# A change to a kernel

A Trainium2 kernel in raw Bass. Each change is traced through the code before it is run; then its result is given, and at the end why.

## The inputs

From the reference program:

~~~python
kernel_name = 'mk_adaln_ffn_d1_seqx_r2_c5e9a0'
~~~

The reference program's inputs, by name, type and shape:

~~~text
x: float32 [8, 512, 2048]
itok_B_6_15: int32 [8]
L0_cond_base_weight: float32 [2048, 2048]
L0_cond_base_bias: float32 [2048]
L0_cond_lora_A_w: float32 [32, 16, 2048]
L0_cond_lora_B_w: float32 [32, 2048, 16]
L0_ffn_Wq: float32 [64, 2048]
L0_ffn_Wr: float32 [48, 64]
L0_ffn_aux_keys: float32 [512, 64]
L0_ffn_aux_values: float32 [512, 2048]
L0_ffn_Wvd: float32 [128, 2048]
L0_ffn_Wvu: float32 [2048, 128]
L0_ffn_Wu1: float32 [512, 2048]
L0_ffn_bu1: float32 [512]
L0_ffn_Wu2: float32 [1, 512]
L0_ffn_bu2: float32 [1]
L0_ffn_gate_w1: float32 []
L0_ffn_gate_bias: float32 []
L0_ffn_log_rel: float32 [512]
~~~

## The kernel

This version passes the check below. Parts that the changes do not touch are left out, as marked.

~~~python
import concourse.bass as bass
from concourse import mybir
from contextlib import ExitStack
P = 128
D = 2048
KT = D // P
NB = 8
S = 512
TT = S // P
RANK = 16
KL = 6 * RANK
BOT = 64
# ... lines 13 to 18 left out
HT = KT // 2
WT = HT * P
NPAIR = NB // 2
NPROD = 7
PAIR = NPROD * HT
TILES = NPAIR * PAIR
NX = 12
NXR = 8
NW = 3
NWR = 3
# ... lines 29 to 31 left out
M1, M2, M6, M7, M4, M5, M3 = range(NPROD)
# ... lines 33 to 53 left out
):
# ... lines 55 to 59 left out
    ADD, SUB, MULT = ALU.add, ALU.subtract, ALU.mult
    a7_dram = nc.dram_tensor("a7_dram", (TT, P, SLOTS), f32, kind="Internal").ap()
    r_dram = nc.dram_tensor("r_dram", (KT, P, 2, S), f32, kind="Internal").ap()
    h_dram = nc.dram_tensor("h_dram", (NB, KT, P, S), f32, kind="Internal").ap()
    s2_dram = nc.dram_tensor("s2_dram", (HT, P, S), f32, kind="Internal").ap()
    t_dram = nc.dram_tensor("t_dram", (3, HT, P, WT), f32, kind="Internal").ap()
    T1, T3, T4 = range(3)
    ctx = ExitStack()
    with ctx:
        def sem(name):
            return ctx.enter_context(nc.semaphore(name))
        def wait(eng, semaphore, value):
            if value > 0:
                eng.wait_ge(semaphore, value)
        place = [(nc.sbuf_base + 63) // 64 * 64]
# ... lines 75 to 81 left out
        def sb(name, shape, dt=f32):
            here = place[0]
            place[0] += size(shape)
            return at(here, name, shape, dt)
        def region(n):
            here = place[0]
            place[0] += n
# ... lines 89 to 96 left out
        at_wraw = region(NWR * 4 * K)
# ... lines 98 to 120 left out
        norm_t = sb("norm_t", [P, NB, TT])
        rowsum = sb("rowsum", [P, 1])
        inv_t = sb("inv_t", [P, 1])
        sg = sb("sg", [P, TT])
        un = sb("un", [P, TT])
        gt = sb("gt", [P, 2, TT])
        keep = sb("keep", [P, TT])
        carrier = sb("carrier", [P, 1])
        xop = at(at_xop, "xop", [P, NX, 2, S], f32r)
        u_t = at(at_u, "u_t", [P, HT, S])
        v_t = at(at_v, "v_t", [P, HT, S])
        wsp = at(at_wsp, "wsp", [P, NW, 2, WT], f32r)
        wraw = at(at_wraw, "wraw", [P, NWR, WT])
        xraw = at(at_xraw, "xraw", [P, NXR, S])
# ... lines 135 to 140 stand in the diff
        b_sp = at(at_lora + 4 * K, "b_sp", [KL, 2, S], f32r)
        ax1 = at(at_lora + 8 * K, "ax1", [KL, S], f32r)
        ax2 = at(at_lora + 10 * K, "ax2", [KL, S], f32r)
        v_sp = at(at_t, "v_sp", [P, 2, TT, VB], f32r)
        g_a = at(at_t + 4 * K, "g_a", [P, SLOTS], f32r)
        g_b = at(at_t + 6 * K, "g_b", [P, SLOTS], f32r)
        k_a = at(at_t + 8 * K, "k_a", [P, SLOTS], f32r)
        k_b = at(at_t + 10 * K, "k_b", [P, SLOTS], f32r)
        wvd_sb = at(at_t + 12 * K, "wvd_sb", [P, KT, VB])
        values_in = at(at_t + 20 * K, "values_in", [P, 2, SLOTS])
        vw_sb = at(at_t + 24 * K, "vw_sb", [P, SLOTS])
        keys_sb = at(at_t + 26 * K, "keys_sb", [BOT, SLOTS])
        rk_sb = at(at_t + 28 * K, "rk_sb", [RDIM, SLOTS])
        fac = at(at_t + 30 * K, "fac", [P, SLOTS])
# ... lines 155 to 183 left out
        bank = [ctx.enter_context(nc.psum_tensor(f"bank{i}", [P, 512], f32)) for i in range(8)]
        main_ps = bank[0:NBANK]
        lora_ps, stat_bank, set_a, set_b = bank[4:8]
        stat_ps = stat_bank[:, 0:2 * TT]
        u_ps = bank[0:4]
        aux_bank, wz_ps, q_ps, s_ps = bank[4:8]
        learned_ps = wz_ps[:, 2 * P:2 * P + TT]
        mean_ps = wz_ps[:, 2 * P + 8:2 * P + 9]
        consts = sem("consts")
        ids_in = sem("ids_in")
        small_in = sem("small_in")
        w_in = [sem(f"w_in{i}") for i in range(NWR)]
        xr_in = [sem(f"xr_in{i}") for i in range(NXR)]
        t_moved = [sem(f"t_moved{i}") for i in range(HT)]
# ... lines 198 to 204 stand in the diff
        s3_ready = sem("s3_ready")
        s4_ready = sem("s4_ready")
        s2_out = [sem(f"s2_out{i}") for i in range(HT)]
        wh_ready = sem("wh_ready")
        wl_ready = sem("wl_ready")
        xh_ready = sem("xh_ready")
        xl_ready = sem("xl_ready")
        x_used = sem("x_used")
        main_done = sem("main_done")
        m1_kept = sem("m1_kept")
        u_ready = sem("u_ready")
        v_ready = sem("v_ready")
        u4_ready = sem("u4_ready")
# ... lines 218 to 276 left out
        rsum_ready = sem("rsum_ready")
        wgt_ready = sem("wgt_ready")
        wt_done = sem("wt_done")
        wth_ready = sem("wth_ready")
        wtl_ready = sem("wtl_ready")
        z_done = sem("z_done")
        zh_ready = sem("zh_ready")
        zl_ready = sem("zl_ready")
        aux_done = sem("aux_done")
        r_ready = sem("r_ready")
        out_ready = sem("out_ready")
        step_out = [sem(f"step_out{i}") for i in range(4)]
        r67_in = [sem(f"r67_in{i}") for i in range(4)]
# ... lines 290 to 296 stand in the diff
        last7_ready = sem("last7_ready")
        last_out = sem("last_out")
        SEL_STEPS = 2
        MSK_STEPS = 2
        GATE_STEPS = 8
        def tile_of(g):
            return g // PAIR, g // HT % NPROD, g % HT
        def h_index(p, q, o):
            return (p * 4 + H_PRODUCTS.index(q)) * HT + o
        def h_place(p, q, o):
            return {M2: (2 * p, o), M4: (2 * p + 1, o), M5: (2 * p + 1, HT + o), M3: (2 * p, HT + o)}[q]
        def x_index(p, q, k):
            return (p * NPROD + q) * HT + k
        def x_hi(i):
            return xop[:, i % NX, 0, :]
# ... lines 312 to 323 stand in the diff
                continue
            early = p == 0 and q == M7
            entries.append((g - 3 if early else g - 2, 0, "tile", g))
        second = [("wu", j) for j in range(6)] + [("wq", 0), ("wu", 6), ("wu", 7), ("wvu", 0), ("wvu", 1)]
        entries += [(TILES - HT + i, 2, kind, j) for i, (kind, j) in enumerate(second)]
        entries.sort(key=lambda e: (e[0], e[1], e[3]))
        W_PLACE = {(kind, g): n for n, (_, _, kind, g) in enumerate(entries)}
        def w_raw(kind, g):
            return wraw[:, W_PLACE[kind, g] % NWR, :]
        def wait_w(eng, kind, g):
            n = W_PLACE[kind, g]
# ... lines 335 to 350 stand in the diff
        FIRST_X = (("x12", 1), ("a21", 0), ("a21", 1), ("a21", 3), ("x12", 4), ("x12", 4), ("x12", 6), ("a21", 7))
        for p in range(NPAIR):
            if p > 0:
                x_entries += [("x12", p, k) for k in range(HT)]
            x_entries += [("x22s", p, k) for k in range(HT)]
            x_entries += [("x22", p, k) for k in range(HT)]
            for k in range(HT):
                x_entries += [("b21", p, k), ("x22b", p, k)]
            for k in range(HT):
                x_entries += [("x12s", p, k), ("s2", p, k)]
            if p < NPAIR - 1:
                for k in range(HT):
                    x_entries += [("x11", p + 1, k), ("a21", p + 1, k)]
        X_PLACE = {e: n for n, e in enumerate(x_entries)}
        OPERAND = {"x11": M1, "x12": M2, "x22s": M6, "x22": M4, "x22b": M5, "x12s": M3}
        SOURCE = {M1: "x11", M2: "x12", M6: "x22s", M4: "x22", M5: "x22b", M3: "x12s"}
        def x_raw(name, p, k):
            return xraw[:, X_PLACE[name, p, k] % NXR, :]
        def wait_x(eng, name, p, k):
            n = X_PLACE[name, p, k]
            eng.wait_ge(xr_in[n % NXR], 16 * (n // NXR + 1))
        def wait_x_used(eng, i):
            n, k = i // HT, i % HT
            if k == HT - 1:
                eng.wait_ge(main_done, (n + 1) * HT)
            else:
                eng.wait_ge(x_used, n * (HT - 1) + k + 1)
        def prepared(p, q):
            return (p, q + 1) if q < M3 else (p + 1, M1)
        B_SPLIT = {(M1, 5): 0, (M2, 2): 1, (M7, 6): 2, (M4, 2): 3, (M4, 6): 4, (M5, 2): 5, (M5, 6): 6, (M3, 2): 7}
# ... lines 381 to 385 left out
        STATS_AT = {(M3, 3): 0, (M1, 3): -1}
# ... lines 387 to 390 left out
        def stats_at(p, q, o):
            seg = 2 * p + STATS_AT[q, o] if (q, o) in STATS_AT else -1
            return seg if seg >= 0 else None
        LAST = (NPAIR - 1) * PAIR
        VALUES_AT = {LAST + M7 * HT + i: i for i in range(KT)}
# ... lines 396 to 437 left out
        block = ctx.enter_context(nc.Block())
        @block.sync
        def _(sp):
            def adapter(b):
                return sp.value_load(ids_sb[0:1, bass.ds(b, 1)], min_val=0, max_val=lora_a.shape[0] - 1)
            def load_w(n):
                when, _, kind, g = entries[n]
                if n >= NWR:
                    _, _, old, og = entries[n - NWR]
                    if old == "tile":
                        p, q, o = tile_of(og)
                        sp.wait_ge(wl_ready, og + 1)
                        if p == 0 and q == M7:
# ... lines 451 to 458 stand in the diff
                        sp.wait_ge(wql_ready, 1)
                into, done = wraw[:, n % NWR, :], w_in[n % NWR]
                if kind == "wu":
                    sp.dma_start(into.rearrange("p (k f) -> p k f", k=2),
                                 x[NB, 2 * g:2 * g + 2].rearrange("k p f -> p k f")).then_inc(done, 16)
                elif kind == "wq":
                    sp.dma_start(into.rearrange("p (k f) -> p k f", k=KT),
                                 w[0:KT, :, D:D + BOT].rearrange("k p f -> p k f")).then_inc(done, 16)
                elif kind == "wvu":
                    sp.dma_start(into, w[KT, :, g * WT:(g + 1) * WT]).then_inc(done, 16)
                elif kind == "t1":
# ... lines 470 to 477 stand in the diff
                        src = w[o, :, WT:2 * WT]
                    elif q == M1 or (p == 0 and q == M7):
                        src = w[o, :, 0:WT]
                    elif q == M3:
                        src = w[HT + o, :, WT:2 * WT]
                    else:
# ... lines 484 to 494 stand in the diff
                    old, op, ok = x_entries[n - NXR]
                    if old in OPERAND:
                        sp.wait_ge(xl_ready, x_index(op, OPERAND[old], ok) + 1)
                    if old in ("a21", "x11"):
                        sp.wait_ge(s3_ready, HT * op + ok + 1)
                    if old == "x22s":
                        sp.wait_ge(s2_out[ok], 16 * (op + 1))
                    if old == "b21":
                        sp.wait_ge(s1_ready, HT * op + ok + 1)
                    if old == "s2":
                        sp.wait_ge(s4_ready, HT * op + ok + 1)
                into, done = xraw[:, n % NXR, :], xr_in[n % NXR]
                if name == "s2":
                    sp.wait_ge(s2_out[k], 16 * (p + 1))
                    sp.dma_start(into, s2_dram[k]).then_inc(done, 16)
                else:
                    b = 2 * p + (name in ("a21", "b21", "x22s", "x22", "x22b"))
                    half = 0 if name in ("x11", "a21", "b21") else HT
                    sp.dma_start(into, x[b, half + k]).then_inc(done, 16)
            def load_a(p):
                wait(sp, al_ready, p)
                for i in range(2):
                    sp.dma_start(a_raw[:, i, :, :], lora_a[adapter(2 * p + i)]).then_inc(a_in, 16)
            def load_b(p, j):
                b, c = b_place(p, j)
                wait(sp, bl_ready, 8 * p + j)
                which = adapter(b)
                for r in range(6):
                    sp.dma_start(b_raw[r * RANK:(r + 1) * RANK, :], lora_b[which, c]).then_inc(b_in, 16)
            def load_t(o):
                sp.dma_start(t_res[:, o, :], w[o, :, 0:WT]).then_inc(t_moved[o], 16)
# ... lines 526 to 532 stand in the diff
                sp.dma_start(v_t[:, k, :], x[0, k]).then_inc(v_in[k], 16)
            def load_h(m):
                c, k = m // KT, m % KT
                if m == 0:
                    sp.wait_ge(v_ready, HT * NPAIR)
                    sp.wait_ge(h_ready, h_index(NPAIR - 1, M5, HT - 1) + 1)
                wait(sp, hl_ready, m - 3)
                if k == 0 and c % 2 == 0:
                    stored(4 * HT * (c // 2 + 1))
                sp.dma_start(hraw[:, m % 4, :], h_dram[c, k]).then_inc(hr_in[m % 4], 16)
            def stored(done):
                for i in range(NST):
                    sp.wait_ge(h_out[i], 16 * ((done - i + NST - 1) // NST))
            def load_r(n):
# ... lines 547 to 555 left out
                wait(sp, r_ready, n - 3)
# ... lines 557 to 589 left out
            for dst, src in ((bu2_sb, bu2), (gw_sb, gate_w1), (gb_sb, gate_bias)):
                sp.dma_start(dst[:], src.broadcast_to([P, 1])).then_inc(small_in, 16)
            nw, nx = 0, 0
            for g in range(TILES):
                p, q, o = tile_of(g)
                while nw < len(entries) and entries[nw][0] <= g + 1:
# ... lines 596 to 604 left out
                elif q == M2:
                    upto = X_PLACE["x22s", p, o]
                elif q == M6:
                    upto = X_PLACE["x22s", p, HT - 1]
                elif q == M7:
                    upto = X_PLACE["x22", p, o]
                elif q == M4:
                    upto = X_PLACE["x22b", p, o]
                elif q == M5:
                    upto = X_PLACE["s2", p, o]
                elif p < NPAIR - 1:
                    upto = X_PLACE["a21", p + 1, o]
                else:
                    upto = nx - 1
# ... lines 619 to 624 stand in the diff
                    if (aq, ao) in B_SPLIT:
                        load_b(ap, B_SPLIT[aq, ao])
                if q == M3 and o == 1 and p < NPAIR - 1:
                    load_a(p + 1)
                if q == M3 and o == 2 and p == NPAIR - 1:
                    for m in range(4):
                        load_h(m)
                if g == LAST + M6 * HT + 7:
                    sp.wait_ge(wl_ready, LAST + M7 * HT)
                    sp.dma_start(wvd_sb[:], wvd_t).then_inc(wvd_in, 16)
                if g + 1 in VALUES_AT:
                    i = VALUES_AT[g + 1]
                    wait(sp, vslice_used, i - 1)
                    sp.dma_start(values_in[:, i % 2, :], values_t[i]).then_inc(values_ready[i % 2], 16)
# ... lines 639 to 645 left out
            while nw < len(entries):
# ... lines 647 to 684 left out
        def _(pool):
            filled = ((ones[:], 1.0), (ident[:], 0.0), (a_sp[:].bitcast(f32), 0.0))
            for i, (tile, value) in enumerate(filled):
                wait(pool, consts, i)
# ... lines 689 to 692 left out
            def make_s3(p, k):
# ... lines 694 to 702 left out
                pool.tensor_tensor(v_t[:, k, :], x_raw("a21", p, k), first, SUB).then_inc(s3_ready, 1)
# ... lines 704 to 713 left out
            def make_s4(p, k):
# ... lines 715 to 717 left out
                pool.tensor_tensor(tile, tile, x_raw("s2", p, k), SUB).then_inc(s4_ready, 1)
            for g in range(TILES):
                p, q, o = tile_of(g)
# ... lines 721 to 730 left out
                if g == LAST + M6 * HT + 7:
                    pool.wait_ge(wl_ready, LAST + M7 * HT)
# ... lines 733 to 759 left out
        def _(act):
            def to_hi(dst, src):
                return act.activation(dst, src, ACT.Copy)
            def keep_m1(g):
                p, q, o = tile_of(g)
# ... lines 765 to 768 left out
            def split_w_hi(g):
                p, q, o = tile_of(g)
                wait(act, main_done, g - NW + 1)
                if q == M6 or (p == 0 and q == M1):
                    if q == M1:
                        act.wait_ge(t_moved[o], 16)
                    else:
                        act.wait_ge(t_ready, t_count("t2", o))
                    src = t_res[:, o, :]
                else:
                    wait_w(act, "tile", g)
                    if p == 0 and q == M7:
                        act.wait_ge(t_ready, t_count("t3", o))
# ... lines 782 to 794 stand in the diff
                to_hi(a_sp[:, :, 0, 0:RANK], a_raw[:, 0, :, :])
                to_hi(a_sp[:, 0:HT, 1, 0:RANK], a_raw[:, 1, 0:HT, :])
                to_hi(a_sp[:, :, 3, 0:RANK], a_raw[:, 1, :, :]).then_inc(ah_ready, 1)
            def split_b_hi(p, j):
                act.wait_ge(b_in, 6 * 16 * (8 * p + j + 1))
                wait(act, lb_done, (8 * p + j - 1) * 4)
                to_hi(b_sp[:, j % 2, :], b_raw[:]).then_inc(bh_ready, 1)
            def split_x_hi(p, q, k):
                i = x_index(p, q, k)
                if i >= NX:
                    wait_x_used(act, i - NX)
                if q == M7:
                    act.wait_ge(s3_ready, HT * p + k + 1)
                    src = v_t[:, k, :]
                elif p == 0 and q == M1:
                    act.wait_ge(v_in[k], 16)
                    src = v_t[:, k, :]
                else:
# ... lines 813 to 819 left out
                    src = x_raw(SOURCE[q], p, k)
                to_hi(x_hi(i), src).then_inc(xh_ready, 1)
                if q == M6:
                    if p > 0:
                        act.wait_ge(s4_ready, HT * (p - 1) + k + 1)
                    act.dma_start(s2_dram[k], src).then_inc(s2_out[k], 16)
            def ax1_hi(p):
                act.wait_ge(lora1_done, p + 1)
                wait(act, lb_done, 4 * HT * p)
# ... lines 829 to 834 left out
            def square_and_store(g):
                p, q, o = tile_of(g)
# ... lines 837 to 872 left out
            def split_wu_hi(j):
                wait_w(act, "wu", j)
                raw = w_raw("wu", j).rearrange("p (k f) -> p k f", k=2)
# ... lines 876 to 888 left out
            def split_wq_hi():
                wait_w(act, "wq", 0)
                act.wait_ge(lora2_done, NPAIR)
                to_hi(wq_sp[:, :, 0:BOT], w_raw("wq", 0).rearrange("p (k f) -> p k f", k=KT)).then_inc(wqh_ready, 1)
            def split_wvu_hi(j):
                wait_w(act, "wvu", j)
                act.wait_ge(h_ready, 4 * HT * NPAIR)
                to_hi(wvu_sp[:, 0, j * WT:(j + 1) * WT], w_raw("wvu", j)).then_inc(vuh_ready, 1)
            def h_hi(m):
                act.wait_ge(hr_in[m % 4], 16 * (m // 4 + 1))
                wait(act, h_used, m - 3)
                if m == 0:
                    act.wait_ge(h_ready, h_index(NPAIR - 1, M5, HT - 1) + 1)
                if m == 2:
                    act.wait_ge(lb_done, 4 * HT * NPAIR)
                to_hi(h_sp[m % 4][:, 0, :], hraw[:, m % 4, :]).then_inc(hh_ready, 1)
# ... lines 905 to 911 stand in the diff
                    to_hi(wsp[:, 0, 0, f], t_res[:, 0, f]).then_inc(wh_ready, 1)
            act.wait_ge(consts, 1)
            act.activation(nmax[:, 0:1], ones[:, 0:1], ACT.Copy)
            split_x_hi(0, M1, 0)
            first_w_hi(0)
            split_x_hi(0, M1, 1)
            split_x_hi(0, M1, 2)
            first_w_hi(1)
            split_x_hi(0, M1, 3)
            split_x_hi(0, M1, 4)
            first_w_hi(2)
            split_x_hi(0, M1, 5)
            first_w_hi(3)
            split_x_hi(0, M1, 6)
            split_x_hi(0, M1, 7)
            act.wait_ge(consts, 3)
            split_a_hi(0)
            split_w_hi(1)
            for g in range(TILES):
                p, q, o = tile_of(g)
                if (q, o) == (M2, 1):
                    ax1_hi(p)
                if (q, o) == (M4, 1):
                    ax2_hi(p)
                if g > 0 and tile_of(g - 1)[1] == M1:
                    keep_m1(g - 1)
                if g + 2 < TILES:
# ... lines 939 to 946 stand in the diff
                    split_b_hi(p, B_SPLIT[q, o])
                if q == M3 and o == 4 and p < NPAIR - 1:
                    split_a_hi(p + 1)
                pp, pq = prepared(p, q)
# ... lines 951 to 956 stand in the diff
                    values_hi()
                if g == LAST + M5 * HT + 6:
                    router_keys_copy()
                if g == LAST + M5 * HT + 7:
                    router_factor_copy()
                if g == LAST + M3 * HT + 1:
                    keys_hi()
                if p == NPAIR - 1 and q == M3:
                    if o < 6:
                        split_wu_hi(o)
                    elif o == 6:
                        split_wq_hi()
                    else:
# ... lines 970 to 975 left out
            def gelu(c, m):
                act.wait_ge(u_done, FT * c + m + 1)
                if m == 0:
                    wait(act, acc_step, c * FT)
# ... lines 980 to 985 left out
            def h7_hi(n):
                act.wait_ge(rxh_in[n % 4], 32 * (n // 4 + 1))
                wait(act, h7_used, n - 1)
                to_hi(h7_sp[n % 2][:, 0, :], r_h[:, n % 4, :]).then_inc(h7h_ready, 1)
            def query_copy(b):
# ... lines 991 to 996 left out
                wait(act, qf_ready, QPOS[b])
# ... lines 998 to 1009 left out
            def sigmoid_learned(b):
                act.wait_ge(learned_done, b + 1)
                wait(act, gate_step, GATE_STEPS * b)
# ... lines 1013 to 1032 left out
            def wt_hi(i):
                b, t = i // TT, i % TT
                act.wait_ge(wt_done, i + 1)
                if t % 2 == 0 and i < NB * TT - 2:
                    wait(act, z_done, b * (TT // 2) + t // 2)
                to_hi(wt_place(b, t // 2)[:, 0, :, t % 2, :], turn_bank(i)[:].rearrange("p (s t) -> p s t", s=TT)).then_inc(wth_ready, 1)
            def z_hi(b, half):
                act.wait_ge(z_done, b * (TT // 2) + half + 1)
                wait(act, aux_done, (b - 1) * KT)
# ... lines 1042 to 1122 left out
        def _(dve):
            def lo(dst, src, hi):
                return dve.tensor_tensor(dst, src, hi.bitcast(f32), SUB)
            def split_w_lo(g):
                p, q, o = tile_of(g)
                dve.wait_ge(wh_ready, g + 1)
                src = t_res[:, o, :] if q == M6 or (p == 0 and q == M1) else w_raw("tile", g)
                lo(wsp[:, g % NW, 1, :], src, wsp[:, g % NW, 0, :]).then_inc(wl_ready, 1)
            def make_t1(o):
                wait_w(dve, "t1", o)
                dve.wait_ge(wl_ready, o + 1)
                dve.tensor_tensor(t_res[:, o, :], w_raw("t1", o), t_res[:, o, :], SUB).then_inc(t_ready, 1)
            def make_t2(o):
                wait_w(dve, "t2", o)
# ... lines 1137 to 1145 stand in the diff
                dve.wait_ge(t_ready, t_count("t2", o))
                dve.tensor_tensor(w_raw("tile", g), w_raw("tile", g), t_res[:, o, :], SUB).then_inc(t_ready, 1)
            def split_a_lo(p):
                dve.wait_ge(ah_ready, p + 1)
                lo(a_sp[:, :, 0, RANK:], a_raw[:, 0, :, :], a_sp[:, :, 0, 0:RANK])
                lo(a_sp[:, 0:HT, 1, RANK:], a_raw[:, 1, 0:HT, :], a_sp[:, 0:HT, 1, 0:RANK])
                lo(a_sp[:, :, 3, RANK:], a_raw[:, 1, :, :], a_sp[:, :, 3, 0:RANK]).then_inc(al_ready, 1)
            def split_b_lo(p, j):
                dve.wait_ge(bh_ready, 8 * p + j + 1)
                lo(b_sp[64:KL, j % 2, :], b_raw[64:KL, :], b_sp[64:KL, j % 2, :]).then_inc(bl_ready, 1)
            def split_x_lo(p, q, k):
                i = x_index(p, q, k)
                dve.wait_ge(xh_ready, i + 1)
                src = v_t[:, k, :] if q == M7 or (p == 0 and q == M1) else x_raw(SOURCE[q], p, k)
                lo(x_lo(i), src, x_hi(i)).then_inc(xl_ready, 1)
# ... lines 1161 to 1166 left out
            def combine(g):
                p, q, o = tile_of(g)
# ... lines 1169 to 1173 left out
                if q == M7:
                    dve.wait_ge(main_done, g + 1)
                    dve.wait_ge(u_ready, HT * p + o + 1)
                    dve.wait_ge(xl_ready, x_index(p, M7, o) + 1)
# ... lines 1178 to 1183 left out
            def finish(g):
                p, q, o = tile_of(g)
# ... lines 1186 to 1194 left out
                else:
                    dve.wait_ge(v_ready, HT * p + o + 1)
                    rest = v_t[:, o, :]
                wait(dve, h_out[n % NST], 16 * (n // NST))
                wait(dve, sum_ready, n - NST + 1)
                if n == 0:
                    dve.wait_ge(small_in, 96)
                dve.scalar_tensor_tensor(stage[:, n % NST, 0, :], main_ps[g % NBANK][:], bias_sb[:, of:of + 1], rest,
                                         ADD, ADD).then_inc(h_ready, 1)
            def add_sums(g):
                p, q, o = tile_of(g)
                n = h_index(p, q, o)
                seg = segment(p, q)
                into = sums[:, seg % 2, :, :]
# ... lines 1209 to 1214 stand in the diff
                    dve.tensor_tensor(into, into, stage[:, n % NST, :, :], ADD).then_inc(sum_ready, 1)
            def copy_stats(seg):
                dve.wait_ge(stats_done, seg + 1)
                dve.tensor_copy(stats[:, segment_of_batch(seg), :, :], stat_ps.rearrange("p (a t) -> p a t", a=2))\
                    .then_inc(stats_ready, 1)
            def values_lo():
                dve.wait_ge(setup_act, 2)
                lo(v_sp[:, 1, :, :], set_b[:].rearrange("p (s v) -> p s v", s=TT), v_sp[:, 0, :, :])\
                    .then_inc(setup_dve, 1)
            def factors_lo():
                dve.wait_ge(setup_act, 5)
                dve.wait_ge(consts, 6)
                lo(g_b[0:BOT, :], fac[0:BOT, :], g_a[0:BOT, :])
                lo(g_b[96:97, :], fac[96:97, :], g_b[96:97, :]).then_inc(setup_dve, 1)
# ... lines 1229 to 1232 left out
            def split_wu_lo(j):
                raw = w_raw("wu", j).rearrange("p (k f) -> p k f", k=2)
# ... lines 1235 to 1238 left out
            def split_wq_lo():
                dve.wait_ge(wqh_ready, 1)
                lo(wq_sp[:, :, BOT:], w_raw("wq", 0).rearrange("p (k f) -> p k f", k=KT), wq_sp[:, :, 0:BOT])\
                    .then_inc(wql_ready, 1)
            def split_wvu_lo(j):
                dve.wait_ge(vuh_ready, j + 1)
                f = slice(j * WT, (j + 1) * WT)
                lo(wvu_sp[:, 1, f], w_raw("wvu", j), wvu_sp[:, 0, f]).then_inc(vul_ready, 1)
# ... lines 1247 to 1249 left out
            def first_w_lo(j):
                f = slice(j * WT // 4, (j + 1) * WT // 4)
                if j < 3:
                    dve.wait_ge(first_hi, j + 1)
                    lo(wsp[:, 0, 1, f], t_res[:, 0, f], wsp[:, 0, 0, f]).then_inc(first_lo, 1)
                else:
                    dve.wait_ge(wh_ready, 1)
                    lo(wsp[:, 0, 1, f], t_res[:, 0, f], wsp[:, 0, 0, f]).then_inc(wl_ready, 1)
# ... lines 1258 to 1269 left out
            split_a_lo(0)
            split_w_lo(1)
            for g in range(TILES):
                p, q, o = tile_of(g)
                if (q, o) == (M2, 1):
                    ax1_lo(p)
                if (q, o) == (M4, 1):
                    ax2_lo(p)
                if g > 0:
                    combine(g - 1)
                if g + 2 < TILES:
                    split_w_lo(g + 2)
                if g in T1_AT:
# ... lines 1283 to 1290 stand in the diff
                    split_b_lo(p, B_SPLIT[q, o])
                if q == M3 and o == 4 and p < NPAIR - 1:
                    split_a_lo(p + 1)
                pp, pq = prepared(p, q)
                if pp < NPAIR:
                    for k in PREP_AT.get(o, ()):
                        split_x_lo(pp, pq, k)
                if stats_at(p, q, o - 1) is not None:
                    copy_stats(stats_at(p, q, o - 1))
                if g == LAST + M5 * HT + 1:
                    values_lo()
                if g == LAST + M5 * HT + 7:
                    factors_lo()
                if g == LAST + M3 * HT + 1:
                    keys_lo()
                if p == NPAIR - 1 and q == M3:
                    if o < 6:
                        split_wu_lo(o)
                    elif o == 6:
                        split_wq_lo()
                    else:
                        split_wu_lo(6)
                    if o >= HT - 2:
                        h_lo(o - HT + 2)
                if g > 1 and tile_of(g - 2)[1] in H_PRODUCTS:
# ... lines 1316 to 1321 stand in the diff
            add_sums(TILES - 1)
            def carry():
                dve.memset(carrier[:], 0.0)
            def h7_lo(n):
                dve.wait_ge(h7h_ready, n + 1)
                lo(h7_sp[n % 2][:, 1, :], r_h[:, n % 4, :], h7_sp[n % 2][:, 0, :]).then_inc(h7l_ready, 1)
            def query_sum(b):
                ps = aux_bank if b == EARLY else q_ps
                dve.wait_ge(qt_ready, QPOS[b] + 1)
                wait(dve, qab_ready, QPOS[b])
                wait(dve, qh_ready, 2 * QPOS[b])
                dve.tensor_tensor(q_sum[:], ps[0:BOT, :], q_top[:], ADD).then_inc(qf_ready, 1)
            def query_lo(b):
# ... lines 1335 to 1340 left out
            def selected(n):
# ... lines 1342 to 1345 left out
                wait(dve, msk_step, MSK_STEPS * (n - 2) + 1)
# ... lines 1347 to 1351 left out
            def masked(n):
# ... lines 1353 to 1356 left out
                if b == EARLY:
                    wait(dve, a7_out, 16 * t)
                elif b > 0:
                    dve.wait_ge(wt_done, (b - 1) * TT + t + 1)
                dve.scalar_tensor_tensor(tile, rep[:, n % 2, :], CHOSEN, s_ps[:], SUB, ADD).then_inc(msk_step, 1)
                dve.wait_ge(msk_step, MSK_STEPS * n + 1)
                wait(dve, exp_ready, n - 3)
                dve.tensor_reduce(nmax[:, col:col + 1], tile, AX.X, ALU.max, negate=True).then_inc(msk_step, 1)
            def normalise(n):
# ... lines 1366 to 1368 left out
                wait(dve, wgt_ready, n - 3)
# ... lines 1370 to 1391 left out
            def variances():
# ... lines 1393 to 1397 left out
                dve.scalar_tensor_tensor(var_t[:], stats[:, :, 1, :], 1.0 / D, mean_t[:], MULT, SUB).then_inc(mstep, 1)
# ... lines 1399 to 1410 left out
            def gelu_sum(c, m):
                if m == 0:
                    wait(dve, learned_done, c)
# ... lines 1414 to 1420 left out
            def clipped(c):
# ... lines 1422 to 1430 left out
                dve.tensor_scalar(un[:], un[:], 0.5, 1.0 / 1.5, SUB, MULT).then_inc(gate_step, 1)
# ... lines 1432 to 1531 left out
        def _(pe):
            def lora_b(g):
                p, q, o = tile_of(g)
# ... lines 1535 to 1546 left out
            def lora_a_step(p, q, k):
# ... lines 1548 to 1552 left out
                kk = k if q in (M1, M7) else HT + k
# ... lines 1554 to 1561 left out
            def stats_pass(seg):
                p = seg // 2
                pe.wait_ge(sum_ready, 4 * HT * p + (3 * HT, 4 * HT)[seg % 2])
                wait(pe, stats_ready, seg)
                for i in range(2):
                    for t in range(TT):
                        last = pe.matmul(stat_ps[:, i * TT + t:i * TT + t + 1], sums[:, seg % 2, i, t * P:(t + 1) * P],
# ... lines 1569 to 1588 left out
            for g in range(TILES):
                p, q, o = tile_of(g)
                ps = main_ps[g % NBANK][:]
                slot = g % NW
                if g >= NBANK:
                    ep, eq, eo = tile_of(g - NBANK)
# ... lines 1595 to 1598 left out
                    elif eq == M7:
# ... lines 1600 to 1602 left out
                for k in range(HT):
# ... lines 1604 to 1618 left out
                    if o == 0 and g > 0 and q in (M1, M2, M7, M4):
                        lora_a_step(p, q, k)
                    if k == 5 and g > 0 and tile_of(g - 1)[1] in H_PRODUCTS:
# ... lines 1622 to 1637 left out
            def u_pass(step):
# ... lines 1639 to 1642 left out
                for m in range(FT):
                    if k == 0:
                        if c == 0:
                            pe.wait_ge(h_ready, h_index(*tile_of(TILES - NBANK + m)) + 1)
# ... lines 1647 to 1675 left out
            def learned_pass(c):
                pe.wait_ge(acc_step, (c + 1) * FT)
                wait(pe, zl_ready, c * (TT // 2))
# ... lines 1679 to 1682 left out
            def score_pass(n):
# ... lines 1684 to 1688 left out
                wait(pe, msk_step, MSK_STEPS * (n - 1) + 1)
# ... lines 1690 to 1699 left out
            def turn_pass(i):
                b, t = i // TT, i % TT
                pe.wait_ge(tanh_ready, 2 * b + 1)
                if b < NB - 1:
                    pe.wait_ge(wgt_ready, POS[b, t] + 1)
                    wait(pe, wtl_ready, i)
                    wait(pe, zl_ready, i // 2)
# ... lines 1707 to 1809 left out
def kernel(**inputs):
# ... lines 1811 to 1846 left out
    for name, a in given.items():
        a = np.ascontiguousarray(a)
        arrays[f"in_{name}"] = a
        args.append(nc.dram_tensor(f"in_{name}", a.shape, mybir.dt.from_np(a.dtype), kind="ExternalInput").ap())
    out_t = nc.dram_tensor("out_0", (NB, KT, P, S), mybir.dt.float32, kind="ExternalOutput").ap()
# ... lines 1852 to 1855 left out
~~~

## The check

Each version is built for the chip and then run in the instruction-level simulator with its race detector on. The run must end, and the outputs must be finite and agree with the reference within bounds. A version can fail by a data race, a semaphore race, a deadlock, NaN or inf, wrong values, a read of memory that it has not written, or a refusal by the build. The simulator fills memory that was never written with NaN and refuses most reads of bytes that still belong to an earlier tile.

## Change 1, to the kernel above

~~~diff
--- before.py
+++ after.py
@@ -135,6 +135,7 @@
         t_res = at(at_t, "t_res", [P, HT, WT])
         stage = at(at_stage, "stage", [P, NST, 2, S])
         sums = at(at_sums, "sums", [P, 2, 2, S])
+        t4_raw = sums[:, 0, :, :].rearrange("p a s -> p (a s)")
         a_sp = at(at_asp, "a_sp", [P, KT, 4, 2 * RANK], f32r)
         a_raw = at(at_lora, "a_raw", [P, 2, KT, RANK])
         b_raw = at(at_lora + 2 * K, "b_raw", [KL, S])
@@ -198,7 +199,7 @@
         a_in = sem("a_in")
         b_in = sem("b_in")
         t_ready = sem("t_ready")
-        t_out = [sem(f"t_out{i}") for i in range(NWR)]
+        t3_moved = [sem(f"t3_moved{i}") for i in range(NWR)]
         v_in = [sem(f"v_in{i}") for i in range(HT)]
         s1_ready = sem("s1_ready")
         s2_ready = sem("s2_ready")
@@ -290,7 +291,8 @@
         ev_ready = sem("ev_ready")
         last6_ready = sem("last6_ready")
         pool6_ready = sem("pool6_ready")
-        first_in = [sem(f"first_in{i}") for i in range(3)]
+        t4_in = sem("t4_in")
+        t4_out = sem("t4_out")
         first_hi = sem("first_hi")
         first_lo = sem("first_lo")
         gated_act = sem("gated_act")
@@ -312,12 +314,11 @@
         def x_lo(i):
             return xop[:, i % NX, 1, :]
         PREP_AT = {1: (0,), 2: (1,), 3: (2,), 5: (3,), 7: (4, 5, 6, 7)}
-        T1_AT = dict(zip((1, 2, 3, 4, 5, 6, 9, 11), range(HT)))
-        T2_AT = dict(zip((8, 10, 12, 13, 14, 15, 16, 17), range(HT)))
-        T4_AT = {16 + o: o for o in range(HT)}
+        T1_AT = dict(zip((2, 4, 6, 8, 9, 10, 11, 12), range(HT)))
+        T2_AT = {13 + o: o for o in range(HT)}
+        T4_AT = {14 + 2 * o: o for o in range(HT)}
         T3_AT = {M7 * HT - 3 + o: o for o in range(HT)}
-        entries = [(g, 1, "t1", o) for g, o in T1_AT.items()] + [(g, 1, "t2", o) for g, o in T2_AT.items()] \
-            + [(g, 1, "t4", o) for g, o in T4_AT.items()]
+        entries = [(g, 1, "t1", o) for g, o in T1_AT.items()] + [(g, 1, "t2", o) for g, o in T2_AT.items()]
         for g in range(TILES):
             p, q, o = tile_of(g)
             if q == M6 or (p == 0 and q == M1):
@@ -335,16 +336,17 @@
             eng.wait_ge(w_in[n % NWR], 16 * (n // NWR + 1))
         def is_stored(n):
             kind, g = entries[n][2:4]
-            return kind == "t4" or kind == "tile" and g < PAIR and tile_of(g)[1] == M7
+            return kind == "tile" and g < PAIR and tile_of(g)[1] == M7
         def wait_stored(eng, kind, g):
             n = W_PLACE[kind, g]
-            eng.wait_ge(t_out[n % NWR], 16 * sum(is_stored(i) for i in range(n % NWR, n + 1, NWR)))
+            eng.wait_ge(t3_moved[n % NWR], 16 + 16 * sum(is_stored(i) for i in range(n % NWR, n + 1, NWR)))
         def wait_all_stored(eng):
+            eng.wait_ge(t4_out, 16 * HT)
             for place in range(NWR):
-                eng.wait_ge(t_out[place], 16 * sum(is_stored(i) for i in range(place, len(entries), NWR)))
+                eng.wait_ge(t3_moved[place], 16 + 16 * sum(is_stored(i) for i in range(place, len(entries), NWR)))
         def t_count(what, o):
             order = [(g, 0, "t1", i) for g, i in T1_AT.items()] + [(g, 1, "t2", i) for g, i in T2_AT.items()] \
-                + [(g, 2, "t4", i) for g, i in T4_AT.items()] + [(g, 3, "t3", i) for g, i in T3_AT.items()]
+                + [(g, 2, "t3", i) for g, i in T3_AT.items()] + [(g, 3, "t4", i) for g, i in T4_AT.items()]
             return [e[2:4] for e in sorted(order)].index((what, o)) + 1
         x_entries = [("x12", 0, k) for k in range(4)] + [("a21", 0, k) for k in range(6)] \
             + [("x12", 0, 4), ("x12", 0, 5), ("a21", 0, 6), ("x12", 0, 6), ("x12", 0, 7), ("a21", 0, 7)]
@@ -451,8 +453,6 @@
                             wait_stored(sp, "tile", og)
                     elif old in ("t1", "t2"):
                         sp.wait_ge(t_ready, t_count(old, og))
-                    elif old == "t4":
-                        wait_stored(sp, "t4", og)
                     elif old == "wu":
                         sp.wait_ge(wul_ready, 2 * og + 2)
                     elif old == "wq":
@@ -470,8 +470,6 @@
                     sp.dma_start(into, w[HT + g, :, 0:WT]).then_inc(done, 16)
                 elif kind == "t2":
                     sp.dma_start(into, w[HT + g, :, WT:2 * WT]).then_inc(done, 16)
-                elif kind == "t4":
-                    sp.dma_start(into, w[g, :, WT:2 * WT]).then_inc(done, 16)
                 else:
                     p, q, o = tile_of(g)
                     if q == M2:
@@ -484,11 +482,14 @@
                         if q == M5:
                             sp.wait_ge(t_moved[o], 32)
                         elif p == 0:
-                            wait_stored(sp, "t4", o)
+                            sp.wait_ge(t4_out, 16 * (o + 1))
                         else:
                             wait_all_stored(sp)
                         src = t_dram[{M7: T3, M4: T4, M5: T1}[q], o]
                     sp.dma_start(into, src).then_inc(done, 16)
+            def load_t4(o):
+                wait(sp, t4_out, 16 * o)
+                sp.dma_start(t4_raw, w[o, :, WT:2 * WT]).then_inc(t4_in, 16)
             def load_x(n):
                 name, p, k = x_entries[n]
                 if n >= NXR:
@@ -526,7 +527,7 @@
             def load_first(j):
                 f = slice(j * WT // 4, (j + 1) * WT // 4)
                 if j < 3:
-                    sp.dma_start(t_res[:, 0, f], w[0, :, f]).then_inc(first_in[j], 16)
+                    sp.dma_start(t_res[:, 0, f], w[0, :, f]).then_inc(t3_moved[j], 16)
                 else:
                     sp.dma_start(t_res[:, 0, f], w[0, :, f]).then_inc(t_moved[0], 16)
             def load_x11(k):
@@ -619,6 +620,8 @@
                 while nx <= upto:
                     load_x(nx)
                     nx += 1
+                if g + 1 in T4_AT:
+                    load_t4(T4_AT[g + 1])
                 ahead = g + 1
                 if ahead < TILES:
                     ap, aq, ao = tile_of(ahead)
@@ -782,13 +785,13 @@
                     src = w_raw("tile", g)
                 to_hi(wsp[:, g % NW, 0, :], src).then_inc(wh_ready, 1)
                 if p == 0 and q == M7:
-                    act.dma_start(t_dram[T3, o], src).then_inc(t_out[W_PLACE["tile", g] % NWR], 16)
+                    act.dma_start(t_dram[T3, o], src).then_inc(t3_moved[W_PLACE["tile", g] % NWR], 16)
             def store_t1(o):
                 act.wait_ge(t_ready, t_count("t1", o))
                 act.dma_start(t_dram[T1, o], t_res[:, o, :]).then_inc(t_moved[o], 16)
             def store_t4(o):
                 act.wait_ge(t_ready, t_count("t4", o))
-                act.dma_start(t_dram[T4, o], w_raw("t4", o)).then_inc(t_out[W_PLACE["t4", o] % NWR], 16)
+                act.dma_start(t_dram[T4, o], t4_raw).then_inc(t4_out, 16)
             def split_a_hi(p):
                 act.wait_ge(a_in, 32 * (p + 1))
                 wait(act, lora2_done, p)
@@ -905,7 +908,7 @@
             def first_w_hi(j):
                 f = slice(j * WT // 4, (j + 1) * WT // 4)
                 if j < 3:
-                    act.wait_ge(first_in[j], 16)
+                    act.wait_ge(t3_moved[j], 16)
                     to_hi(wsp[:, 0, 0, f], t_res[:, 0, f]).then_inc(first_hi, 1)
                 else:
                     act.wait_ge(t_moved[0], 16)
@@ -939,8 +942,6 @@
                     split_w_hi(g + 2)
                 if g > 1 and tile_of(g - 2)[1] in H_PRODUCTS:
                     square_and_store(g - 2)
-                if g - 1 in T1_AT:
-                    store_t1(T1_AT[g - 1])
                 if g - 1 in T4_AT:
                     store_t4(T4_AT[g - 1])
                 if (q, o) in B_SPLIT:
@@ -951,6 +952,8 @@
                 if pp < NPAIR:
                     for k in PREP_AT.get(o, ()):
                         split_x_hi(pp, pq, k)
+                if g - 1 in T1_AT:
+                    store_t1(T1_AT[g - 1])
                 if g == LAST + M5 * HT:
                     values_copy()
                 if g == LAST + M5 * HT + 1:
@@ -1137,9 +1140,9 @@
                 dve.wait_ge(t_moved[o], 32)
                 dve.tensor_tensor(t_res[:, o, :], w_raw("t2", o), t_res[:, o, :], SUB).then_inc(t_ready, 1)
             def make_t4(o):
-                wait_w(dve, "t4", o)
+                dve.wait_ge(t4_in, 16 * (o + 1))
                 dve.wait_ge(t_ready, t_count("t2", o))
-                dve.tensor_tensor(w_raw("t4", o), w_raw("t4", o), t_res[:, o, :], SUB).then_inc(t_ready, 1)
+                dve.tensor_tensor(t4_raw, t4_raw, t_res[:, o, :], SUB).then_inc(t_ready, 1)
             def make_t3(o):
                 g = M7 * HT + o
                 wait_w(dve, "tile", g)
@@ -1209,6 +1212,8 @@
                 dve.wait_ge(sq_ready, n + 1)
                 if o == 0 and q in (M2, M4):
                     wait(dve, stats_done, seg - 1)
+                    if seg == 0:
+                        dve.wait_ge(t4_out, 16 * HT)
                     dve.tensor_copy(into, stage[:, n % NST, :, :]).then_inc(sum_ready, 1)
                 else:
                     dve.wait_ge(sum_ready, n)
@@ -1283,8 +1288,6 @@
                     make_t1(T1_AT[g])
                 if g in T2_AT:
                     make_t2(T2_AT[g])
-                if g in T4_AT:
-                    make_t4(T4_AT[g])
                 if g in T3_AT:
                     make_t3(T3_AT[g])
                 if (q, o) in B_SPLIT:
@@ -1316,6 +1319,8 @@
                     add_sums(g - 2)
                 if g > 0 and tile_of(g - 1)[1] in H_PRODUCTS:
                     finish(g - 1)
+                if g in T4_AT:
+                    make_t4(T4_AT[g])
             finish(TILES - 1)
             add_sums(TILES - 2)
             split_wu_lo(7)
~~~

### Trace

1. Hunks in order.
- `t4_raw` becomes a view of `sums[:, 0]`.
- `t_out` (3 semaphores) is replaced by `t3_moved` (3).
- `first_in` is removed, and `t4_in` and `t4_out` are added.
- `T1_AT`, `T2_AT`, `T4_AT` and `entries` are rescheduled, and t4 leaves the wraw ring.
- `is_stored`, `wait_stored`, `wait_all_stored` and `t_count` are changed.
- `load_w` loses its t4 branches, and M4 loads of pair 0 wait on `t4_out`.
- `load_t4` is added on sync, and `load_first` increments `t3_moved[j]`.
- The stores of T3 and T4 get new semaphores, and `first_w_hi` waits on `t3_moved`.
- `store_t1` moves after the x splits.
- `make_t4` works on `t4_raw` and moves to the end of the vector iteration.
- `add_sums` gains a `t4_out` wait at segment 0.

2. Shape of `t4_raw`. `sums` is [P, 2, 2, S], so `sums[:, 0]` is [P, 2, 512], contiguous, and flattens to 1024 fp32. WT = 8*128 = 1024. The DMA source `w[o, :, WT:2*WT]`, `t_res[:, o, :]` and `t_dram[T4, o]` all have 1024 columns. Everything is in SBUF or DRAM, which is legal for VectorE and DMA. No SBUF is added, and the semaphore count falls by one.

3. New ring order, with n as the place:
- 0 t1_0, 1 t1_1, 2 tile8, 3 t1_2, 4 tile9, 5 tile10, 6 t1_3, 7 tile11, 8 t1_4
- 9 tile12, 10 t1_5, 11 tile13, 12 t1_6, 13 tile14, 14 t1_7, 15 tile15
- 16 to 23 t2_0 to t2_7, 24 to 31 tiles 24 to 31, 32 tile32.

Sync issues an entry in iteration when-1. Does any reload wait on something later in the sync stream?
- n=3 (sync 5) waits for t1_0, made at vector g=2.
- n=8 (sync 8) waits for tile10, split at vector g=8. That needs `main_done` 8, so PE tile 7. Its operands came earlier. The M2 x operands prepared at g=7 reach x12 k=7 (x entry 14), loaded by sync 7, since `FIRST_X[7]` goes to a21 7.
- n=10 (sync 9) waits for tile11, split at vector g=9 behind `ax1_lo`. `ax1_hi` waits for `lora1_done`, a PE product of work around tile 8. All of its x and w loads precede sync 9, as far as the printed lines show.

The old schedule had the same distance: t1_6 waited on tile10 and t2_1 on tile11. The dependency points backwards in both.

4. Middle and end of the ring.
- n=12 (sync 10) waits for tile12 at vector 10.
- n=16 (sync 12) waits for tile14 at vector 12.
- n=18 (sync 14) waits for tile15 at vector 13.
- n=24 (sync 20) waits for t2_5 at vector 18, and n=26 (sync 22) for t2_7 at vector 20.
- n=27 (sync 23) waits for tile24, split at vector 22 and stored at scalar 22.
- n=32 (sync 29) waits for tile29, split at vector 27.

None is circular.

5. T1, T2 and the moved `store_t1`. T1 is made at g = 2, 4, 6, 8, 9, 10, 11, 12, and `make_t1` waits for `wl_ready` o+1. Tile 7 is split at g=5, before g=12. `store_t1` runs at scalar g = 3 to 13. `make_t2(0)` at vector 13 waits for `t_moved[0]` 32, issued at scalar 3. `make_t2(7)` at vector 20 waits on scalar 13. M6 tile 16+o is split at scalar 14+o and waits for t2_o, made at vector 13+o. The move past `split_x_hi` holds up only waits several iterations later, so this closes.

6. Does `t_count` match the vector order? Within an iteration the code does T1, T2, T3 and, at the end, T4. The ranks are t1 0, t2 1, t3 2, t4 3. At g=14 that is t2_1 then t4_0, and at g=22 t3_1 then t4_4. The counts match. `make_t4(o)` at 14+2o needs t2_o from 13+o, and `make_t3(o)` at 21+o also comes after it.

7. `t3_moved` merges two users, so can different increments meet one wait? `load_first` puts 16 on each of places 0, 1 and 2. Scalar waits for 16 in `first_w_hi`, and only scalar issues the T3 stores, much later in its own stream. Tile 24+o has place o%3. Its store makes 32 the first time, and `wait_stored` asks 16 + 16*1 = 32 for n=24. The next store into place 0 comes from n=27, whose load sync issues only after that wait. The totals are 3, 3 and 2 stores, and `wait_all_stored` asks 64, 64 and 48. Each count includes the first load. No wait is ambiguous.

8. T4 staging chain. `load_t4(o)` on sync 13+2o does `wait(sp, t4_out, 16 * o)`. `make_t4(o)` waits for `t4_in` 16*(o+1), then increments `t_ready`. `store_t4(o)` on scalar 15+2o waits for that count and increments `t4_out`. Only one transfer is in flight per semaphore, so the full 16 means landed, which is what the Trainium skill's DMA page requires. The reload comes after the store has read the bytes, and vector's in-place write is ordered both ways.

9. Does that chain deadlock? For o=1, sync 15 waits for the store at scalar 15. That needs `make_t4(0)` at vector 14, loaded by sync 13. Scalar 15 first splits tile 17 (`main_done` 15, t2_1 at vector 13+1=14, before `make_t4(0)`).
For o=5, sync 23 waits for scalar 23, which splits tile 25. That needs t3_1 from vector 22 and ring entry 25 from sync 21.
For o=7, sync 27 waits for scalar 27, which splits tile 29. Its entry was loaded at sync 25, and `main_done` 27 needs tile 26. M7's x operands were prepared by g=23. The x22 prep at vector 26 uses k=1, loaded at sync 25. `load_b` after `load_t4` serves only iteration g+1. No cycle.

10. Is `sums[:, 0]` idle while T4 uses it? If `segment(0, M2)` were 0, `add_sums(8)` at vector 10 would wait for `t4_out` 128 and hang. `segment` itself is left out. `stats_pass` requires `4*HT*p + 3*HT` sums for an even segment and 4*HT for an odd one. The order of sums is M2, M4, M5, M3, so 24 sums cover M2, M4 and M5. An even segment is thus M4 with M5, and the odd one M2 with M3. `STATS_AT` agrees: (M3, 3) gives 2p, and the next pair's M1 gives 2p+1. `wait(dve, stats_done, seg - 1)` also fits these numbers. M2 of pair 0 therefore uses `sums[:, 1]`, disjoint from `t4_raw`.

11. First use of `sums[:, 0]` as sums: `add_sums(32)` at vector 34, with `seg == 0`, waits for `t4_out` 16*8 = 128. `store_t4(7)` is issued at scalar 29, which does not depend on vector 34. The copy overwrites all 1024 columns, so no T4 residue enters the sums. Any other alias of `at_sums` is in left-out lines.

12. Readers of the stored T4. M4 tile 32+o of pair 0 waits for `t4_out` 16*(o+1). Later pairs wait for 128 and all T3 stores. M5 still waits for `t_moved[o]` 32. No printed line still names `t_out`, `first_in` or ring kind t4.

13. Weighing. The riskiest new access is T4 staging inside `sums[:, 0]`. It closes by the `t4_out` 128 wait under `seg == 0`, together with the segment order that `stats_pass` implies. The merged `t3_moved` counts and the new ring order also close. No fault was found, so the forecast is that it passes.

Verdict before the run: it passes the check (chance of passing: 88 in 100).

### Result

The version passed the check. It also gave the right result on a Trainium2 chip.

## Why change 1 passed

A near version deadlocked:

~~~text
DeadlockException: Deadlock detected!
simulate(): machine quiescent with 17 timeline(s) still parked — deadlock:
  Core 0: SP waits for ACT, ACT waits for SP.
  Core 0: SP is stuck at I-435 (DMACopy, kernel.py:474): t_out0 (Sem125) is 96 and must be >= 112. ACT I-4259 (DMACopy, kernel.py:791) would add 16, but comes 1 instruction after I-4257, where ACT is stuck; 1 more instruction would add to it.
  Core 0: ACT is stuck at I-4257 (Activation, kernel.py:762): xr_in7 (Sem113) is 48 and must be >= 64. SP I-438 (DMACopy, kernel.py:513) would add 16, but comes 2 instructions after I-435, where SP is stuck; 31 more instructions would add to it.
[cut]
~~~

From that version to this one (the hunks that bear on the fault; 10 others are left out):

~~~diff
--- before.py
+++ after.py
@@ -315,8 +317,7 @@
         T1_AT = dict(zip((2, 4, 6, 8, 9, 10, 11, 12), range(HT)))
         T2_AT = {13 + o: o for o in range(HT)}
-        T4_AT = {18 + 2 * o: o for o in range(HT)}
+        T4_AT = {14 + 2 * o: o for o in range(HT)}
         T3_AT = {M7 * HT - 3 + o: o for o in range(HT)}
-        entries = [(g, 1, "t1", o) for g, o in T1_AT.items()] + [(g, 1, "t2", o) for g, o in T2_AT.items()] \
-            + [(g, 1, "t4", o) for g, o in T4_AT.items()]
+        entries = [(g, 1, "t1", o) for g, o in T1_AT.items()] + [(g, 1, "t2", o) for g, o in T2_AT.items()]
         for g in range(TILES):
             p, q, o = tile_of(g)
@@ -452,6 +454,4 @@
                     elif old in ("t1", "t2"):
                         sp.wait_ge(t_ready, t_count(old, og))
-                    elif old == "t4":
-                        wait_stored(sp, "t4", og)
                     elif old == "wu":
                         sp.wait_ge(wul_ready, 2 * og + 2)
@@ -471,6 +471,4 @@
                 elif kind == "t2":
                     sp.dma_start(into, w[HT + g, :, WT:2 * WT]).then_inc(done, 16)
-                elif kind == "t4":
-                    sp.dma_start(into, w[g, :, WT:2 * WT]).then_inc(done, 16)
                 else:
                     p, q, o = tile_of(g)
@@ -485,9 +483,12 @@
                             sp.wait_ge(t_moved[o], 32)
                         elif p == 0:
-                            wait_stored(sp, "t4", o)
+                            sp.wait_ge(t4_out, 16 * (o + 1))
                         else:
                             wait_all_stored(sp)
                         src = t_dram[{M7: T3, M4: T4, M5: T1}[q], o]
                     sp.dma_start(into, src).then_inc(done, 16)
+            def load_t4(o):
+                wait(sp, t4_out, 16 * o)
+                sp.dma_start(t4_raw, w[o, :, WT:2 * WT]).then_inc(t4_in, 16)
             def load_x(n):
                 name, p, k = x_entries[n]
@@ -620,4 +621,6 @@
                     load_x(nx)
                     nx += 1
+                if g + 1 in T4_AT:
+                    load_t4(T4_AT[g + 1])
                 ahead = g + 1
                 if ahead < TILES:
@@ -789,5 +792,5 @@
             def store_t4(o):
                 act.wait_ge(t_ready, t_count("t4", o))
-                act.dma_start(t_dram[T4, o], w_raw("t4", o)).then_inc(t_out[W_PLACE["t4", o] % NWR], 16)
+                act.dma_start(t_dram[T4, o], t4_raw).then_inc(t4_out, 16)
             def split_a_hi(p):
                 act.wait_ge(a_in, 32 * (p + 1))
@@ -940,4 +943,6 @@
                 if g > 1 and tile_of(g - 2)[1] in H_PRODUCTS:
                     square_and_store(g - 2)
+                if g - 1 in T4_AT:
+                    store_t4(T4_AT[g - 1])
                 if (q, o) in B_SPLIT:
                     split_b_hi(p, B_SPLIT[q, o])
@@ -950,6 +955,4 @@
                 if g - 1 in T1_AT:
                     store_t1(T1_AT[g - 1])
-                if g - 1 in T4_AT:
-                    store_t4(T4_AT[g - 1])
                 if g == LAST + M5 * HT:
                     values_copy()
@@ -1210,4 +1213,6 @@
                 if o == 0 and q in (M2, M4):
                     wait(dve, stats_done, seg - 1)
+                    if seg == 0:
+                        dve.wait_ge(t4_out, 16 * HT)
                     dve.tensor_copy(into, stage[:, n % NST, :, :]).then_inc(sum_ready, 1)
                 else:
~~~

The place most easily broken is the wait of sync for a scalar-engine store while scalar still needs x loads from sync. The code's rule: each queue runs in order, so nothing sync waits for may stand behind an unissued load.

The near version broke it in sync iteration 31. With `T4_AT = {18 + 2 * o ...}`, t4_7 is ring entry 42, place 0, and must wait for the store of t4_6, entry 39. Place 0 then holds seven stored entries (21, 24, 27, 30, 33, 36, 39): 16*7 = 112, as in the message, with 96 present. That store stood after `split_x_hi` in scalar iteration 31. The split of x22 k=7, x entry 31, needs `xr_in7` at 16*(31//8+1) = 64, but `load_x` runs after `load_w` in sync iteration 31.

Now t4 is out of the ring. `load_t4` follows the `load_x` loop, `wait(sp, t4_out, 16 * o)` needs a store that precedes that iteration's x splits, and the last T4 load is in sync iteration 27. Which of these changes would suffice alone was not run; the order of `load_t4` after `load_x` likely would. `sums[:, 0]` is held until `dve.wait_ge(t4_out, 16 * HT)`.

The trace in hindsight. The forecast was right. Step 9 decided it, by finding that each T4 wait reaches a store whose needs were issued earlier; steps 3 and 4 cleared the ring. Step 9 sampled o=1, 5 and 7 and did not name what separates this from the near version: the store before `split_x_hi`, and `load_t4` after `load_x`. At iteration 15 scalar prepares k 4 to 7 of M6, and k=7 needs `x22s` 7, which sync loads in iteration 15, so that placement gives the margin there. At iteration 23 it also prepares k 4 to 7, but those M7 splits read `v_t` and wait for `s3_ready`, not for an x load of that iteration. Recounted: ring places 0 to 32, `t3_moved` 64, 64, 48. Step 3 leaned on left-out M1 load and lora lines, step 10 inferred the left-out `segment`, and step 11 left other aliases of `at_sums` open; the simulator pass settles these for the simulator.

To carry over. When a change moves a DMA store on one queue or a buffer wait on another, check in each trip, above all the one that prepares several operands, that the waiting queue has already issued every load the storing engine needs before that store.
